# A change to a kernel

A Trainium2 kernel in raw Bass. Each change is traced through the code before it is run; then its result is given, and at the end why.

## The inputs

The reference program's inputs, by name, type and shape:

~~~text
x: float32 [32, 128, 128]
cond_1024: float32 [32, 128]
L0_cond_W_z: float32 [128, 128]
L0_cond_U_z: float32 [128, 128]
L0_cond_C_z: float32 [128, 128]
L0_cond_b_z: float32 [128]
L0_cond_W_r: float32 [128, 128]
L0_cond_U_r: float32 [128, 128]
L0_cond_C_r: float32 [128, 128]
L0_cond_b_r: float32 [128]
L0_cond_W: float32 [128, 128]
L0_cond_U: float32 [128, 128]
L0_cond_C: float32 [128, 128]
L0_cond_b: float32 [128]
L1_cond_router_w: float32 [8, 128]
L1_cond_router_t_w: float32 [8, 128]
L1_cond_router_bias: float32 [8]
L1_cond_sw1: float32 [256, 128]
L1_cond_sw3: float32 [256, 128]
L1_cond_sw2: float32 [128, 256]
L1_cond_rw1: float32 [8, 64, 128]
L1_cond_rw2: float32 [8, 128, 64]
L2_cond_base_up: float32 [128, 128]
L2_cond_base_down: float32 [128, 128]
L2_cond_ln_gamma: float32 [128]
L2_cond_ln_beta: float32 [128]
L2_cond_W1: float32 [128, 128]
L2_cond_bias1: float32 [128]
L2_cond_W2: float32 [128, 4096]
L2_cond_bias2: float32 [4096]
L3_cond_Wx: float32 [128, 128]
L3_cond_Wh: float32 [128, 128]
L3_cond_b: float32 [128]
~~~

## The kernel

This version passes the check below. Parts that the changes do not touch are left out, as marked.

~~~python
import concourse.bass as bass
from concourse import mybir
from contextlib import ExitStack
B, T, D = 32, 128, 128
NE, HR, HS = 8, 64, 256
R = 8
ST = 8
NC = T // ST
CB = ST * B
GB = 16
ROUTER_EPS = 1e-9
LN_EPS = 1e-5
EULER = 2.718281828459045
V_R, V_Z, V_H, V_T, V_B, V_END = 0, 128, 256, 384, 392, 520
# ... lines 15 to 20 left out
M_END = M_RB + 16
A_DOWN, A_UP, A_W1, A_GAMMA, A_BETA, A_BIAS1, A_BIAS2, A_WX, A_WH = 0, 128, 256, 384, 385, 386, 387, 419, 547
A_END = A_WH + 128
K_ID, K_HOT, K_MASK, K_LT = 0, 128, 128 + CB, 128 + CB + GB
K_END = K_LT + NE * NE
A1, B1, A2, B2 = range(4)
def recurrent_stack_kernel(nc, x_t, gru_pack, add_rows, cond_nat, moe_pack, ada_pack, w2_pack, const_pack, out_t):
# ... lines 28 to 30 left out
    with ctx:
# ... lines 32 to 35 left out
        def sem(name):
            return ctx.enter_context(nc.semaphore(name))
# ... lines 38 to 40 left out
        moe = sb("moe", [128, M_END])
        ada = sb("ada", [128, A_END])
# ... lines 43 to 45 left out
        hot = sb("hot", [96, CB], bf16)
        vparts = sb("vparts", [96, V_END], bf16)
# ... lines 48 to 52 left out
        x0_hi, x0_lo = sb("x0_hi", [128, CB], f32r), sb("x0_lo", [128, CB], f32r)
        filler = sb("filler", [128, 256], bf16)
        adapt = sb("adapt", [128, 4, B, R])
        adapt_t = sb("adapt_t", [128, 2, 2, 128])
# ... lines 57 to 59 left out
        neglog, expneg = sb("neglog", [128, 2 * NE]), sb("expneg", [128, 2, 2 * NE])
# ... lines 61 to 65 left out
        x0 = [sb(f"x0_{p}", [128, CB]) for p in range(2)]
        x1 = sb("x1", [128, CB])
        x2 = [sb(f"x2_{p}", [128, CB]) for p in range(2)]
        rnn = [sb(f"rnn{p}", [128, CB]) for p in range(2)]
        yout = [sb(f"yout{p}", [128, CB]) for p in range(2)]
        rgate, zgate, cand = sb("rgate", [128, B]), sb("zgate", [128, B]), sb("cand", [128, B])
        rh, keep, take = sb("rh", [128, B]), sb("keep", [128, B]), sb("take", [128, B])
        shared = sb("shared", [128, 2, CB])
        hid = sb("hid", [128, 4, CB])
# ... lines 75 to 80 left out
        proj = sb("proj", [128, 2, ST, GB])
        mid = sb("mid", [128, CB])
        ps_rh = [bank(f"ps_rh{p}") for p in range(2)]
        ps_z = [bank(f"ps_z{p}") for p in range(2)]
        ps_n = bank("ps_n")
        ps_a, ps_b, ps_c = bank("ps_a"), bank("ps_b"), bank("ps_c")
        s_cond_w, s_gru, s_rows, s_cond, s_moe, s_ada, s_const, s_h30 = (
# ... lines 88 to 91 left out
        y_stored = [sem(f"y_stored{p}") for p in range(2)]
# ... lines 93 to 105 left out
        n_mm, n_ready = sem("rnn_mm"), sem("rnn_ready")
        x_hi_ready, x_lo_ready, x0_hi_ready, x0_lo_ready = (sem(n) for n in ("x_high", "x_low", "x0_high", "x0_low"))
        x0_ready, router_mm, neg_ready, exp_ready, sum_ready, gate_chain, gates_ready = (sem(n) for n in (
            "x0_ready", "router_mm", "neg_logits_ready", "exp_ready", "exp_plus_one_ready", "gates_chain",
            "gates_ready"))
        sw1_mm, sw3_mm, sig_ready, sa_ready, shared_ready = (sem(n) for n in (
            "sw1_mm", "sw3_mm", "sigmoid_ready", "silu_ready", "shared_hidden_ready"))
        even_ready = sem("even_gates_ready")
        wide_ready = sem("gates_wide_half")
        rw1_mm, gelu_ready, gate_tp, hid_ready = (sem(n) for n in (
            "rw1_mm_half", "gelu_half", "gates_transposed_half", "hidden_half"))
        moe_mm, x1_ready = sem("moe_out_mm"), sem("x1_ready")
        u_mm, um_ready, pre_mm, mid_ready = (sem(n) for n in (
# ... lines 119 to 124 stand in the diff
            return slice(s * B, (s + n) * B)
        score, biased, rank = sel[:, 0], sel[:, 1], sel[:, 2]
        by_e = biased.unsqueeze(3).broadcast_to([128, 2, NE, NE])
        by_j = biased.unsqueeze(2).broadcast_to([128, 2, NE, NE])
        above, at_least, beats = pair[:, 0], pair[:, 1], pair[:, 2]
        chosen, picked, scaled_gates, even_gates = (gmask[:, n] for n in range(4))
# ... lines 131 to 139 stand in the diff
        GATE_STEPS, OTHER = 17, 13
        RNN_EARLY = 3
        def RNN_STEP(c, s):
            return c * ST + (s + RNN_EARLY - 3 * ST)
        def run_iterations(iteration, eng):
            for c in range(FIRST_LOOP):
                iteration(c // 2, c % 2)
# ... lines 147 to 154 stand in the diff
        def of_parity(h, p, lag):
            return h + (p - lag) // 2 + 1
        block = ctx.enter_context(nc.Block())
        @block.sync
        def _(sp):
            sp.dma_start(gru[:, 0:G_W], gru_pack[:, 0:G_W]).then_inc(s_cond_w, 16)
            sp.dma_start(xin[0][:, :], x_t[:, 0:CB]).then_inc(x_loaded[0], 16)
            sp.dma_start(gru[:, G_W:G_END], gru_pack[:, G_W:G_END]).then_inc(s_gru, 16)
            sp.dma_start(xin[1][:, :], x_t[:, CB:2 * CB]).then_inc(x_loaded[1], 16)
            sp.dma_start(rnn[1][:, cols(ST - 1)], gru_pack[:, 0:B]).then_inc(s_h30, 16)
            sp.dma_start(ada[:, :], ada_pack).then_inc(s_ada, 16)
            for m in range(4):
                sp.dma_start(w2[:, m], w2_pack[:, m]).then_inc(s_w2[m], 16)
            sp.dma_start(moe[:, :], moe_pack).then_inc(s_moe, 16)
            def iteration(h, p):
                c = 2 * h + p
                if has(c, -1) and not (isinstance(c, int) and c == 0):
                    sp.wait_ge(x0_ready, c)
                    sp.dma_start(xin[1 - p][:, :], x_t[:, bass.ds(c * CB + CB, CB)]).then_inc(x_loaded[1 - p], 16)
                if has(c, 3):
# ... lines 175 to 182 stand in the diff
                pool.wait_ge(x_hi_ready, k + 1)
                pool.tensor_tensor(x_lo[:, :], xin[p][:, :], x_hi[:, :].bitcast(f32),
                                   ALU.subtract).then_inc(x_lo_ready, 1)
            pool.memset(filler[:, :], 0.0).then_inc(s_fill, 1)
            pool.memset(hist[1][:, cols(ST - 1)], 0.0).then_inc(h_zero, 1)
# ... lines 188 to 195 left out
            pool.tensor_scalar(u_scaled[:, 0:2 * D], gru[:, G_U:G_U + 2 * D], 0.5, None, ALU.mult).then_inc(u_ready, 1)
# ... lines 197 to 201 left out
            def iteration(h, p):
                c = 2 * h + p
                if has(c, 1):
                    pool.wait_ge(neg_ready, c)
                    pool.tensor_tensor(expneg[:, 0, :], euler[:, :], neglog[:, :], ALU.pow).then_inc(exp_ready, 1)
                    pool.wait_ge(exp_ready, c)
                    pool.tensor_tensor(expneg[:, 1, :], expneg[:, 0, :], ones_wide[:, :], ALU.add).then_inc(sum_ready, 1)
                if has(c, 0) and has(c, -1):
                    low_x(c + 1, 1 - p)
                if has(c, 1):
                    pool.wait_ge(gate_chain, (c - 1) * (GATE_STEPS - 1) + OTHER + 1)
                    pool.tensor_tensor(even_gates, chosen, wide(other), ALU.mult).then_inc(even_ready, 1)
                if has(c, 3):
                    pool.wait_ge(x2_ready, c - 2)
                    pool.wait_ge(n_ready, c * ST - 2 * ST)
                    need(pool, y_stored[1 - p], 16 * of_parity(h, p, 5))
# ... lines 218 to 229 stand in the diff
            mm(ps_b[0:96, 0:V_B], gru[:, G_COND:G_COND + 96], gru[:, G_C:G_C + V_B], start=True,
               stop=True).then_inc(v_mm, 1)
            keep_warm(WARM_SPLIT // 2)
            pe.wait_ge(ln_dve, LN_OUT)
            pe.wait_ge(s_const, 16)
            nc.tensor.transpose(ps_c[:, 0:B], lnbuf[:, 3, :], ident[0:B, 0:B]).then_inc(ln_tp, 1)
            keep_warm(WARM_SPLIT // 2)
            def high_product(out, w, s_hi, first):
                mm(out, w, s_hi, start=first, stop=False, skip_group_check=True)
            def high_products(out, w_hi, w_lo, s_hi, first):
# ... lines 240 to 272 left out
            def adapter_mm(part_rank):
# ... lines 274 to 281 left out
                last = mm(bank_m[:, r * B:(r + 1) * B], w2[:, m, r, :], adah[:, 3, :], start=True, stop=True)
                if r == R - 1:
                    last.then_inc(w_mm, 1)
            def setup(c, s, slot):
# ... lines 286 to 290 left out
                if c == 0:
                    first = sum(ADAPTER_MM[:2 * s + slot])
                    for part_rank in range(first, first + ADAPTER_MM[2 * s + slot]):
                        adapter_mm(part_rank)
                if (c, s, slot) == (1, 1, 0):
                    pe.wait_ge(w_out, 4)
                    for k, m in enumerate((A1, B2)):
                        for g in range(2):
                            last = nc.tensor.transpose(ps_a[:, (2 * k + g) * 128:(2 * k + g + 1) * 128],
                                                       adapt[:, m, g * GB:(g + 1) * GB, :], ident)
                    last.then_inc(t_mm, 1)
            def group(t, g):
                return t.rearrange("p (t b) -> p t b", b=B)[:, :, g * GB:(g + 1) * GB]
            def down_product(c):
                pe.wait_ge(x1_ready, c - 1)
                mm(ps_a[:, 0:CB], ada[:, A_DOWN:A_DOWN + D], x1[:, :], start=True, stop=False, skip_group_check=True)
            def low_rank(part, src, done):
                for g in range(2):
                    last = mm(ps_a[:, CB + g * 128:CB + (g + 1) * 128], adapt[:, part, g * GB:(g + 1) * GB, :],
                              group(src[:, :], g), start=False, stop=True, skip_group_check=True)
                last.then_inc(done, 1)
            def u_product():
                low_rank(A2, x1, u_mm)
            def v_product():
                low_rank(B1, mid, v_product_mm)
            def add_low_rank(c, masked, k, done):
                pe.wait_ge(masked, c - 1)
                for g in range(2):
                    last = mm(group(ps_a[:, 0:CB], g), adapt_t[:, k, g, :], proj[:, g], start=False, stop=True,
                              skip_group_check=True)
                last.then_inc(done, 1)
            def up_product_of_mid(c):
                pe.wait_ge(mid_ready, c - 1)
                mm(ps_a[:, 0:CB], ada[:, A_UP:A_UP + D], mid[:, :], start=True, stop=False, skip_group_check=True)
            def router(c, p):
                pe.wait_ge(x0_ready, c)
                if isinstance(c, int) and c == 1:
                    pe.wait_ge(s_moe, 16)
                    pe.wait_ge(v_ready, 4)
                for k in range(2):
                    tile = slice(k * 128, (k + 1) * 128)
                    mm(ps_b[:, k * NE:(k + 1) * NE], x0[1 - p][:, tile], moe[:, M_RT:M_RT + NE],
                       start=True, stop=False)
                    last = mm(ps_b[:, k * NE:(k + 1) * NE], hot[:, tile], vparts[:, V_T:V_T + NE],
                              start=False, stop=True)
                last.then_inc(router_mm, 1)
            def up_high(out, part, k):
                w = slice(k * 128, (k + 1) * 128)
                high_products(out[:, part * CB:(part + 1) * CB], up_hi[:, w], up_lo[:, w], x0_hi[:, :], part == 0)
            def up_low(out, part, k):
                return low_product(out[:, part * CB:(part + 1) * CB], up_hi[:, k * 128:(k + 1) * 128], x0_lo[:, :])
            def gates_by_row(half):
                out, wide = (ps_c, ps_b)[half], gates_wide[half]
                for k in range(2):
                    for tile in range(2):
                        last = nc.tensor.transpose(
# ... lines 347 to 365 stand in the diff
                        v_product()
                if has(c, 1):
                    if s == 0:
                        router(c, p)
                    if s == 1:
                        pe.wait_ge(x0_lo_ready, c)
                        up_low(ps_c, 0, 0)
                    if s == 2:
                        up_low(ps_b, 0, 2)
                        up_high(ps_b, 1, 3)
                        up_low(ps_b, 1, 3).then_inc(sw3_mm, 1)
                    if s == 3:
                        pe.wait_ge(sa_ready, c)
                        up_high(ps_c, 0, 4)
                    if s == 4:
# ... lines 381 to 384 left out
                        up_low(ps_b, 1, 7).then_inc(rw1_mm, 1)
                    if s == 5:
                        need(pe, x2_ready, c - 1)
                        moe_down(0, 0)
                        moe_down(0, 1)
                    if s == 6:
                        pe.wait_ge(wide_ready, 2 * c - 1)
                        pe.wait_ge(gelu_ready, 2 * c - 1)
                        gates_by_row(0)
                    if s == 7:
                        pe.wait_ge(hid_ready, 2 * c - 1)
# ... lines 396 to 417 stand in the diff
                if s != ST - RNN_EARLY:
                    second_recurrence(c, p, s)
                if has(c, 1):
                    if s == 0:
                        if isinstance(c, int) and c == 1:
                            pe.wait_ge(up_lo_ready, 2)
                        pe.wait_ge(x0_hi_ready, c)
                        up_high(ps_c, 0, 0)
                        up_high(ps_c, 1, 1)
                    if s == 1:
                        up_low(ps_c, 1, 1).then_inc(sw1_mm, 1)
                        pe.wait_ge(neg_ready, c)
# ... lines 430 to 475 left out
            def iteration(h, p):
                c = 2 * h + p
                for s in range(ST):
                    before = hist[p][:, cols(s - 1)] if s else hist[1 - p][:, cols(ST - 1)]
                    if has(c, 0):
                        if isinstance(c, int) and c * ST + s == 0:
                            pe.wait_ge(h_zero, 1)
                            pe.wait_ge(u_ready, 2)
                        need(pe, h_ready, c * ST + s)
                        mm(ps_rh[p][:, cols(s)], gate_u(0), before, start=False, stop=True,
                           skip_group_check=True).then_inc(r_mm, 1)
                        mm(ps_z[p][:, cols(s)], gate_u(1), before, start=False, stop=True,
                           skip_group_check=True).then_inc(z_mm, 1)
                    slot_a(h, p, c, s)
                    if has(c, 0):
                        pe.wait_ge(rh_ready, c * ST + s + 1)
                        mm(ps_rh[p][:, CB + s * B:CB + (s + 1) * B], gate_u(2), rh[:, :], start=False, stop=True,
# ... lines 493 to 498 stand in the diff
            act.dma_start(rows[:, :], add_rows).then_inc(s_rows, 16)
            act.dma_start(const[:, :], const_pack).then_inc(s_const, 16)
            fn = nc.scalar.activation
            act.wait_ge(s_fill, 1)
            fn(table_load[:, :], filler[0:1, 0:1], ACT.Gelu)
            act.wait_ge(x_loaded[0], 16)
            fn(x_hi[:, :], xin[0][:, :], ACT.Copy).then_inc(x_hi_ready, 1)
            act.wait_ge(s_const, 16)
            fn(hot[:, :], const[0:96, K_HOT:K_HOT + CB], ACT.Copy).then_inc(s_hot, 1)
            act.wait_ge(s_gru, 16)
# ... lines 509 to 518 stand in the diff
                if isinstance(c, int) and c == 0 and s in (4, 5):
                    if s == 4:
                        act.wait_ge(s_moe, 16)
                    part = slice((s - 4) * 512, (s - 3) * 512)
                    fn(up_hi[:, part], moe[:, part], ACT.Copy).then_inc(up_hi_ready, 1)
                if isinstance(c, int) and (c, s) == (0, 1):
# ... lines 525 to 532 stand in the diff
                act.wait_ge(gates_ready, c)
                fn(gates_wide[half][:, :, :, :], gates[:, :, 4 * half:4 * half + 4].unsqueeze(3).broadcast_to(
                    [128, 2, NE // 2, HR]), ACT.Copy).then_inc(wide_ready, 1)
# ... lines 536 to 554 stand in the diff
                    if has(c, 0):
                        act.wait_ge(r_mm, c * ST + s + 1)
                        fn(rgate[:, :], ps_rh[p][:, cols(s)], ACT.Tanh, scale=0.5).then_inc(r_ready, 1)
                        act.wait_ge(z_mm, c * ST + s + 1)
                        fn(zgate[:, :], ps_z[p][:, cols(s)], ACT.Tanh, scale=0.5).then_inc(z_ready, 1)
                    slot_a(c, p, s)
                    if has(c, 0):
                        act.wait_ge(c_mm, c * ST + s + 1)
                        fn(cand[:, :], ps_rh[p][:, CB + s * B:CB + (s + 1) * B], ACT.Tanh).then_inc(cand_ready, 1)
                    if s == ST - RNN_EARLY:
                        slot_b(h, c, p, s)
                    if has(c, 3 if s < ST - RNN_EARLY else 2):
                        k = (s + RNN_EARLY) % ST
# ... lines 568 to 578 stand in the diff
            links = [0]
            def link(ins):
                links[0] += 1
                ins.then_inc(setup_chain, 1)
                dve.wait_ge(setup_chain, links[0])
# ... lines 584 to 618 left out
            def setup(c, s, slot):
                if c == 0 and s in (0, 1) and slot:
                    split_terms(slice(V_T, V_END), ((0, 1), (2,))[s])
                if c == 0 and s in (5, 6) and slot:
                    part = slice((s - 5) * 512, (s - 4) * 512)
# ... lines 624 to 636 left out
            def masked(c, done, out_sem):
                dve.wait_ge(done, c - 1)
                v.tensor_tensor(proj[:, :, :, :].rearrange("p g t b -> p (g t) b"),
                                ps_a[:, CB:2 * CB].rearrange("p (n b) -> p n b", b=GB),
                                mask.unsqueeze(1).broadcast_to([128, 2 * ST, GB]), ALU.mult).then_inc(out_sem, 1)
            def gate_steps(c, steps):
                done = (c - 1) * (GATE_STEPS - 1)
                def after(n):
                    dve.wait_ge(gate_chain, done + n + 1)
                for n in steps:
# ... lines 647 to 690 left out
                    if n == 15:
                        after(14)
                        ins = v.tensor_tensor(scaled_gates, picked, wide(scale), ALU.mult)
                    if n == 16:
                        after(15)
                        dve.wait_ge(even_ready, c)
                        v.tensor_tensor(gates[:, :, :], scaled_gates, even_gates, ALU.add).then_inc(gates_ready, 1)
                    else:
                        ins.then_inc(gate_chain, 1)
            def flat(t):
                return t.rearrange("p k n -> p (k n)")
            def gate_half(c, half):
# ... lines 703 to 727 stand in the diff
                        gate_steps(c, range(12, GATE_STEPS))
# ... lines 729 to 737 stand in the diff
                if has(c, 2):
# ... lines 739 to 757 stand in the diff
                    if s == 4:
                        gate_steps(c, range(9, 12))
                    if s == 6:
                        gate_half(c, 1)
                if s == ST - 1 and has(c, 0):
                    dve.wait_ge(h_ready, c * ST + ST)
                    v.scalar_tensor_tensor(x0[p][:, :], hist[p][:, :], 0.5, xin[p][:, :], ALU.mult,
                                           ALU.add).then_inc(x0_ready, 1)
            def iteration(h, p):
                c = 2 * h + p
                for s in range(ST):
                    g = c * ST + s
                    before = hist[p][:, cols(s - 1)] if s else hist[1 - p][:, cols(ST - 1)]
                    if has(c, 0):
                        dve.wait_ge(r_ready, g + 1)
                        v.scalar_tensor_tensor(rh[:, :], rgate[:, :], 1.0, before, ALU.add,
                                               ALU.mult).then_inc(rh_ready, 1)
                        dve.wait_ge(z_ready, g + 1)
                        v.scalar_tensor_tensor(keep[:, :], zgate[:, :], 1.0, before, ALU.subtract,
                                               ALU.mult).then_inc(keep_ready, 1)
                    slot_a(c, p, s)
                    if has(c, 0):
                        dve.wait_ge(keep_ready, g + 1)
                        dve.wait_ge(cand_ready, g + 1)
                        v.scalar_tensor_tensor(take[:, :], zgate[:, :], 1.0, cand[:, :], ALU.add,
                                               ALU.mult).then_inc(take_ready, 1)
                        dve.wait_ge(take_ready, g + 1)
                        v.scalar_tensor_tensor(hist[p][:, cols(s)], keep[:, :], -0.5, take[:, :], ALU.mult,
# ... lines 786 to 791 stand in the diff
    import concourse.bacc as bacc
    from concourse import mybir as mb
    from concourse.bass_utils import run_bass_kernel_spmd
    a = {k: np.asarray(v) for k, v in inputs.items()}
    n = lambda layer, name: a[f"L{layer}_cond_{name}"]
    f32 = np.float32
    x_t = a["x"].transpose(2, 1, 0).reshape(D, T * B)
    cond_t = a["cond_1024"].T
    gru_pack = np.concatenate(
        [cond_t] * 3 + [n(0, "C_r"), n(0, "C_z"), n(0, "C"), n(1, "router_t_w").T,
# ... lines 802 to 814 left out
    hot = np.zeros((128, CB), f32)
    for part in range(3):
        hot[part * B:(part + 1) * B] = np.tile(np.eye(B, dtype=f32), (1, ST))
    mask = np.repeat(np.eye(GB, dtype=f32), R, axis=0)
# ... lines 819 to 832 left out
~~~

## The check

Each version is built for the chip and then run in the instruction-level simulator with its race detector on. The run must end, and the outputs must be finite and agree with the reference within bounds. A version can fail by a data race, a semaphore race, a deadlock, NaN or inf, wrong values, a read of memory that it has not written, or a refusal by the build. The simulator fills memory that was never written with NaN and refuses most reads of bytes that still belong to an earlier tile.

## Change 1, to the kernel above

~~~diff
--- before.py
+++ after.py
@@ -119,6 +119,9 @@
             "u_mm", "u_masked", "mid_pre_mm", "mid_ready"))
         v_product_mm, vm_ready, ada_mm, x2_ready, y_ready = (sem(n) for n in (
             "v_mm_done", "v_masked", "adapter_out_mm", "x2_ready", "y_ready"))
+        moe_half, x1_half, u_mm_half, um_half, pre_half, mid_half, v_mm_half, vm_half, ada_half, x2_half, y_last = (
+            sem(n) for n in ("moe_out_half", "x1_half", "u_mm_half", "u_masked_half", "mid_pre_half", "mid_half",
+                             "v_mm_half", "v_masked_half", "adapter_out_half", "x2_half", "y_last_step"))
         mask = const[:, K_MASK:K_MASK + GB]
         lt = const[:, K_LT:K_LT + NE * NE].rearrange("p (e j) -> p e j", e=NE)
         def cols(s, n=1):
@@ -131,9 +134,13 @@
         den, den_eps, rden, ok, scale, other = (gst[:, n] for n in range(6))
         def wide(a):
             return a.unsqueeze(2).broadcast_to([128, 2, NE])
+        MOE_BANKS, RNN_BANKS = (ps_a, ps_z[1]), (ps_n, ps_a)
         def has(c, lag):
             return not isinstance(c, int) or 0 <= c - lag < NC
         FIRST_LOOP, LAST_LOOP = 5, 14
+        LAST = NC - 1
+        HALF = (slice(0, CB // 2), slice(CB // 2, CB))
+        HG = CB // 4
         ADAPTER_MM = (0, 0, 0, 0, 2, 3, 2, 2, 2, 3, 2, 4, 2, 4, 2, 4)
         EVACUATE = ((0, 4, 0), (0, 6, 0), (0, 7, 0), (1, 0, 0))
         WARM_START, WARM_SPLIT, WARM = 16, 22, ((4, 5), (0, 3), (1, 2))
@@ -147,8 +154,7 @@
             with eng.Fori(0, (LAST_LOOP + 1 - FIRST_LOOP) // 2) as i:
                 iteration(i + FIRST_LOOP // 2, 1)
                 iteration(i + (FIRST_LOOP + 1) // 2, 0)
-            for c in range(LAST_LOOP + 1, NC + 3):
-                iteration(c // 2, c % 2)
+            iteration(LAST // 2, LAST % 2)
         def need(eng, semaphore, count):
             if not isinstance(count, int) or count > 0:
                 eng.wait_ge(semaphore, count)
@@ -175,8 +181,14 @@
                     sp.wait_ge(y_ready, c - 2)
                     sp.dma_start(out_t[:, bass.ds((c - 3) * CB, CB)], yout[1 - p][:, :]).then_inc(y_stored[1 - p], 16)
             run_iterations(iteration, sp)
-            for p in range(2):
-                sp.wait_ge(y_stored[p], 16 * (NC // 2))
+            iteration(NC // 2, 0)
+            iteration(NC // 2, 1)
+            for count_of, steps in ((y_ready, slice(0, CB - B)), (y_last, slice(CB - B, CB))):
+                sp.wait_ge(count_of, NC if count_of is y_ready else 1)
+                sp.dma_start(out_t[:, LAST * CB + steps.start:LAST * CB + steps.stop],
+                             yout[1][:, steps]).then_inc(y_stored[1], 16)
+            sp.wait_ge(y_stored[0], 16 * (NC // 2))
+            sp.wait_ge(y_stored[1], 16 * (NC // 2 + 1))
         @block.gpsimd
         def _(pool):
             def low_x(k, p):
@@ -218,12 +230,19 @@
                     pool.tensor_tensor(yout[1 - p][:, :], x2[1 - p][:, :], rnn[1 - p][:, :],
                                        ALU.add).then_inc(y_ready, 1)
             run_iterations(iteration, pool)
+            iteration(NC // 2, 0)
+            iteration(NC // 2, 1)
+            pool.wait_ge(x2_half, 2)
+            pool.wait_ge(n_ready, T - 1)
+            pool.wait_ge(y_stored[1], 16 * (NC // 2 - 1))
+            pool.tensor_tensor(yout[1][:, 0:CB - B], x2[1][:, 0:CB - B], rnn[1][:, 0:CB - B],
+                               ALU.add).then_inc(y_ready, 1)
         @block.tensor
         def _(pe):
             mm = nc.tensor.matmul
-            def keep_warm(n):
+            def keep_warm(n, bank_of_zeros=ps_n):
                 for _ in range(n):
-                    mm(ps_n[:, 0:256], filler[:, 0:128], filler[:, :], start=True, stop=True)
+                    mm(bank_of_zeros[:, 0:256], filler[:, 0:128], filler[:, :], start=True, stop=True)
             pe.wait_ge(s_fill, 1)
             keep_warm(WARM_START)
             pe.wait_ge(s_cond_w, 16)
@@ -347,19 +366,18 @@
                             out[:, k * CB + tile * 128:k * CB + (tile + 1) * 128],
                             wide[:, tile, 2 * k:2 * k + 2, :], ident)
                 last.then_inc(gate_tp, 1)
-            def moe_down(k, half):
+            def moe_down(k, half, banks=(ps_a, ps_a)):
                 col, src = (M_SW2 + k * 128, shared[:, k]) if k < 2 else (M_RW2 + (k - 2) * 128, hid[:, k - 2])
                 part = slice(half * 128, (half + 1) * 128)
-                last = mm(ps_a[:, part], moe[:, col:col + 128], src[:, part], start=(k == 0 and half == 0),
+                first = k == 0 and (half == 0 or banks[0] is not banks[1])
+                return mm(banks[half][:, part], moe[:, col:col + 128], src[:, part], start=first,
                           stop=(k == 5), skip_group_check=True)
-                if (k, half) == (5, 1):
-                    last.then_inc(moe_mm, 1)
             def slot_a(h, p, c, s):
                 if isinstance(c, int):
                     setup(c, s, 0)
                 if has(c, 2):
                     if s == 0:
-                        moe_down(5, 1)
+                        moe_down(5, 1).then_inc(moe_mm, 1)
                     if s == 1:
                         u_product()
                     if s == 3:
@@ -396,22 +414,27 @@
                         moe_down(2, 0)
                         moe_down(2, 1)
                         moe_down(3, 0)
+            def rnn_step(q, k, step, out=ps_n):
+                before = rnn[q][:, cols(k - 1)] if k else rnn[1 - q][:, cols(ST - 1)]
+                need(pe, n_ready, step)
+                if isinstance(step, int) and step == 0:
+                    pe.wait_ge(s_h30, 16)
+                mm(out[:, cols(k)], ada[:, A_WH:A_WH + D], before, start=False, stop=True,
+                   skip_group_check=True).then_inc(n_mm, 1)
+            def rnn_input(q, part, out=ps_n):
+                mm(out[:, part], vparts[:, V_B:V_END], hot[:, part], start=True, stop=False,
+                   skip_group_check=True)
+                mm(out[:, part], ada[:, A_WX:A_WX + D], x2[q][:, part], start=False, stop=True,
+                   skip_group_check=True)
             def second_recurrence(c, p, s):
                 if s == ST - RNN_EARLY and has(c, 2):
                     pe.wait_ge(x2_ready, c - 1)
                     need(pe, n_ready, c * ST - 2 * ST)
-                    mm(ps_n[:, 0:CB], vparts[:, V_B:V_END], hot[:, :], start=True, stop=False, skip_group_check=True)
-                    mm(ps_n[:, 0:CB], ada[:, A_WX:A_WX + D], x2[p][:, :], start=False, stop=True,
-                       skip_group_check=True)
+                    rnn_input(p, slice(0, CB))
                 if has(c, 3 if s < ST - RNN_EARLY else 2):
                     k = (s + RNN_EARLY) % ST
                     q = p if s >= ST - RNN_EARLY else 1 - p
-                    before = rnn[q][:, cols(k - 1)] if k else rnn[1 - q][:, cols(ST - 1)]
-                    need(pe, n_ready, RNN_STEP(c, s))
-                    if isinstance(c, int) and RNN_STEP(c, s) == 0:
-                        pe.wait_ge(s_h30, 16)
-                    mm(ps_n[:, cols(k)], ada[:, A_WH:A_WH + D], before, start=False, stop=True,
-                       skip_group_check=True).then_inc(n_mm, 1)
+                    rnn_step(q, k, RNN_STEP(c, s))
             def slot_b(h, p, c, s):
                 if isinstance(c, int):
                     setup(c, s, 1)
@@ -493,6 +516,108 @@
                            skip_group_check=True).then_inc(c_mm, 1)
                     slot_b(h, p, c, s)
             run_iterations(iteration, pe)
+            def step(chunk, k):
+                out = RNN_BANKS[k * 2 // ST] if chunk == LAST else ps_n
+                rnn_step(chunk % 2, k, chunk * ST + k, out)
+            c = NC
+            moe_down(5, 1).then_inc(moe_mm, 1)
+            router(c, 0)
+            step(LAST - 2, 3)
+            pe.wait_ge(x0_hi_ready, c)
+            up_high(ps_c, 0, 0)
+            up_high(ps_c, 1, 1)
+            down_product(c)
+            u_product()
+            pe.wait_ge(x0_lo_ready, c)
+            up_low(ps_c, 0, 0)
+            up_low(ps_c, 1, 1).then_inc(sw1_mm, 1)
+            pe.wait_ge(neg_ready, c)
+            up_high(ps_b, 0, 2)
+            up_high(ps_b, 1, 3)
+            up_low(ps_b, 0, 2)
+            up_low(ps_b, 1, 3).then_inc(sw3_mm, 1)
+            step(LAST - 2, 4)
+            add_low_rank(c, um_ready, 1, pre_mm)
+            step(LAST - 2, 5)
+            up_product_of_mid(c)
+            v_product()
+            step(LAST - 2, 6)
+            for half, read_out in enumerate((sa_ready, shared_ready)):
+                pe.wait_ge(read_out, c)
+                out, k = (ps_c, ps_b)[half], 4 + 2 * half
+                up_high(out, 0, k)
+                up_high(out, 1, k + 1)
+                up_low(out, 0, k)
+                up_low(out, 1, k + 1).then_inc(rw1_mm, 1)
+                if half == 0:
+                    step(LAST - 2, 7)
+            add_low_rank(c, vm_ready, 0, ada_mm)
+            pe.wait_ge(x2_ready, c - 1)
+            pe.wait_ge(n_ready, LAST * ST - ST)
+            rnn_input(0, slice(0, CB))
+            step(LAST - 1, 0)
+            for k in range(2):
+                for half in range(2):
+                    moe_down(k, half, MOE_BANKS)
+            for half in range(2):
+                pe.wait_ge(wide_ready, 2 * c - 1 + half)
+                pe.wait_ge(gelu_ready, 2 * c - 1 + half)
+                gates_by_row(half)
+            step(LAST - 1, 1)
+            pe.wait_ge(hid_ready, 2 * c - 1)
+            for half in range(2):
+                moe_down(2, half, MOE_BANKS)
+                moe_down(3, half, MOE_BANKS)
+            step(LAST - 1, 2)
+            pe.wait_ge(hid_ready, 2 * c)
+            moe_down(4, 0, MOE_BANKS)
+            moe_down(4, 1, MOE_BANKS)
+            pe.wait_ge(hid_ready, 2 * c + 1)
+            moe_down(5, 0, MOE_BANKS).then_inc(moe_half, 1)
+            moe_down(5, 1, MOE_BANKS).then_inc(moe_half, 1)
+            def low_rank_half(h, part, src, ready, done):
+                pe.wait_ge(ready, h + 1)
+                for g in range(2):
+                    last = mm((ps_b, ps_c)[h][:, g * HG:(g + 1) * HG], adapt[:, part, g * GB:(g + 1) * GB, :],
+                              group(src[:, HALF[h]], g), start=(g == 0), stop=True, skip_group_check=True)
+                last.then_inc(done, 1)
+            def add_half(h, base, k, masked_half, done):
+                pe.wait_ge(masked_half, h + 1)
+                for g in range(2):
+                    last = mm(group(base[h][:, 0:CB // 2], g), adapt_t[:, k, g, :],
+                              proj[:, g, h * ST // 2:(h + 1) * ST // 2], start=False, stop=True,
+                              skip_group_check=True)
+                last.then_inc(done, 1)
+            def u_half(h):
+                low_rank_half(h, A2, x1, x1_half, u_mm_half)
+                mm(ps_rh[h][:, 0:CB // 2], ada[:, A_DOWN:A_DOWN + D], x1[:, HALF[h]], start=True, stop=False,
+                   skip_group_check=True)
+            def v_half(h):
+                low_rank_half(h, B1, mid, mid_half, v_mm_half)
+                mm(ps_z[h][:, 0:CB // 2], ada[:, A_UP:A_UP + D], mid[:, HALF[h]], start=True, stop=False,
+                   skip_group_check=True)
+            u_half(0)
+            step(LAST - 1, 3)
+            u_half(1)
+            add_half(0, ps_rh, 1, um_half, pre_half)
+            step(LAST - 1, 4)
+            add_half(1, ps_rh, 1, um_half, pre_half)
+            v_half(0)
+            step(LAST - 1, 5)
+            v_half(1)
+            add_half(0, ps_z, 0, vm_half, ada_half)
+            step(LAST - 1, 6)
+            add_half(1, ps_z, 0, vm_half, ada_half)
+            step(LAST - 1, 7)
+            pe.wait_ge(n_ready, LAST * ST)
+            pe.wait_ge(x2_half, 1)
+            rnn_input(1, HALF[0])
+            step(LAST, 0)
+            pe.wait_ge(x2_half, 2)
+            rnn_input(1, HALF[1], RNN_BANKS[1])
+            for k in range(1, ST):
+                step(LAST, k)
+                keep_warm(1, ps_rh[0])
         @block.scalar
         def _(act):
             act.dma_start(cond[:, :], cond_nat).then_inc(s_cond, 16)
@@ -509,10 +634,23 @@
             fn(gate_hi[:, :], gru[:, G_W:G_U], ACT.Copy).then_inc(gate_hi_ready, 1)
             act.wait_ge(v_mid_ready, 1)
             fn(vparts[32:64, 0:V_T], vtop[32:64, 0:V_T], ACT.Copy).then_inc(v_ready, 1)
+            def high_x0(c, p):
+                act.wait_ge(x0_ready, c)
+                fn(x0_hi[:, :], x0[1 - p][:, :], ACT.Copy).then_inc(x0_hi_ready, 1)
+            def gelu_mid(c):
+                act.wait_ge(pre_mm, c - 1)
+                fn(mid[:, :], ps_a[:, 0:CB], ACT.Gelu).then_inc(mid_ready, 1)
+            def tanh_w1(c):
+                act.wait_ge(sw1_mm, c)
+                fn(shared[:, :, :], ps_c[:, :].rearrange("p (k n) -> p k n", k=2),
+                   ACT.Tanh, scale=0.5).then_inc(sig_ready, 1)
+            def gelu_hidden(c, half):
+                act.wait_ge(rw1_mm, 2 * c - 1 + half)
+                fn(hid[:, 2 * half:2 * half + 2, :], (ps_c, ps_b)[half][:, :].rearrange(
+                    "p (k n) -> p k n", k=2), ACT.Gelu).then_inc(gelu_ready, 1)
             def slot_a(c, p, s):
                 if s == 0 and has(c, 1):
-                    act.wait_ge(x0_ready, c)
-                    fn(x0_hi[:, :], x0[1 - p][:, :], ACT.Copy).then_inc(x0_hi_ready, 1)
+                    high_x0(c, p)
                 if isinstance(c, int) and (c, s) == (0, 2):
                     act.wait_ge(v_mid_ready, 2)
                     fn(vparts[32:64, V_T:], vtop[32:64, V_T:], ACT.Copy).then_inc(v_ready, 1)
@@ -525,8 +663,7 @@
                     act.wait_ge(h2_mm, 1)
                     fn(adah[:, 3, :], ps_c[:, 0:B], ACT.Gelu, bias=ada[:, A_BIAS1:A_BIAS1 + 1]).then_inc(h2_ready, 1)
                 if s == 2 and has(c, 2):
-                    act.wait_ge(pre_mm, c - 1)
-                    fn(mid[:, :], ps_a[:, 0:CB], ACT.Gelu).then_inc(mid_ready, 1)
+                    gelu_mid(c)
                 if s == 6 and has(c, 1):
                     widen(c, 1)
             def widen(c, half):
@@ -536,19 +673,17 @@
             def slot_b(h, c, p, s):
                 if has(c, 1):
                     if s == 1:
-                        act.wait_ge(sw1_mm, c)
-                        fn(shared[:, :, :], ps_c[:, :].rearrange("p (k n) -> p k n", k=2),
-                           ACT.Tanh, scale=0.5).then_inc(sig_ready, 1)
+                        tanh_w1(c)
                     if s in (3, 4):
-                        half = s - 3
-                        act.wait_ge(rw1_mm, 2 * c - 1 + half)
-                        fn(hid[:, 2 * half:2 * half + 2, :], (ps_c, ps_b)[half][:, :].rearrange(
-                            "p (k n) -> p k n", k=2), ACT.Gelu).then_inc(gelu_ready, 1)
+                        gelu_hidden(c, s - 3)
                     if s == 5:
                         widen(c, 0)
                 if s == 1 and has(c, 0) and has(c, -1):
                     act.wait_ge(x_loaded[1 - p], 16 * of_parity(h, p, -1))
                     fn(x_hi[:, :], xin[1 - p][:, :], ACT.Copy).then_inc(x_hi_ready, 1)
+            def rnn_tanh(q, k, step, src=ps_n):
+                act.wait_ge(n_mm, step + 1)
+                fn(rnn[q][:, cols(k)], src[:, cols(k)], ACT.Tanh).then_inc(n_ready, 1)
             def iteration(h, p):
                 c = 2 * h + p
                 for s in range(ST):
@@ -568,11 +703,40 @@
                         q = p if s >= ST - RNN_EARLY else 1 - p
                         if k == 0:
                             need(act, y_ready, c - 3)
-                        act.wait_ge(n_mm, RNN_STEP(c, s) + 1)
-                        fn(rnn[q][:, cols(k)], ps_n[:, cols(k)], ACT.Tanh).then_inc(n_ready, 1)
+                        rnn_tanh(q, k, RNN_STEP(c, s))
                     if s != ST - RNN_EARLY:
                         slot_b(h, c, p, s)
             run_iterations(iteration, act)
+            def step(chunk, k):
+                rnn_tanh(chunk % 2, k, chunk * ST + k, RNN_BANKS[k * 2 // ST] if chunk == LAST else ps_n)
+            def gelu_mid_half(h):
+                act.wait_ge(pre_half, h + 1)
+                fn(mid[:, HALF[h]], ps_rh[h][:, 0:CB // 2], ACT.Gelu).then_inc(mid_half, 1)
+            c = NC
+            high_x0(c, 0)
+            step(LAST - 2, 3)
+            tanh_w1(c)
+            step(LAST - 2, 4)
+            gelu_mid(c)
+            step(LAST - 2, 5)
+            step(LAST - 2, 6)
+            gelu_hidden(c, 0)
+            step(LAST - 2, 7)
+            gelu_hidden(c, 1)
+            step(LAST - 1, 0)
+            widen(c, 0)
+            widen(c, 1)
+            step(LAST - 1, 1)
+            step(LAST - 1, 2)
+            step(LAST - 1, 3)
+            gelu_mid_half(0)
+            step(LAST - 1, 4)
+            gelu_mid_half(1)
+            for k in range(5, ST):
+                step(LAST - 1, k)
+            act.wait_ge(y_ready, NC - 2)
+            for k in range(ST):
+                step(LAST, k)
         @block.vector
         def _(dve):
             v = nc.vector
@@ -703,25 +867,46 @@
                 dve.wait_ge(gate_tp, 2 * c - 1 + half)
                 part = flat(hid[:, 2 * half:2 * half + 2, :])
                 v.tensor_tensor(part, part, (ps_c, ps_b)[half][:, :], ALU.mult).then_inc(hid_ready, 1)
+            def negate_logits(c):
+                dve.wait_ge(router_mm, c)
+                v.tensor_scalar(neglog[:, :], ps_b[:, 0:2 * NE], -1.0, None, ALU.mult).then_inc(neg_ready, 1)
+            def low_x0(c, p):
+                dve.wait_ge(x0_hi_ready, c)
+                v.tensor_tensor(x0_lo[:, :], x0[1 - p][:, :], x0_hi[:, :].bitcast(f32),
+                                ALU.subtract).then_inc(x0_lo_ready, 1)
+            def silu_w1(c):
+                dve.wait_ge(sig_ready, c)
+                v.scalar_tensor_tensor(flat(shared[:, :, :]), flat(shared[:, :, :]), 1.0, ps_c[:, :],
+                                       ALU.add, ALU.mult).then_inc(sa_ready, 1)
+            def times_w3(c):
+                dve.wait_ge(sw3_mm, c)
+                dve.wait_ge(sa_ready, c)
+                v.tensor_tensor(flat(shared[:, :, :]), flat(shared[:, :, :]), ps_b[:, :],
+                                ALU.mult).then_inc(shared_ready, 1)
+            def make_x1(part, p, src, done, count, ready):
+                dve.wait_ge(done, count)
+                v.scalar_tensor_tensor(x1[:, part], src[:, part], 1.0 / 6.0, x0[p][:, part], ALU.mult,
+                                       ALU.add).then_inc(ready, 1)
+            def make_x2(c, p):
+                dve.wait_ge(ada_mm, c - 1)
+                need(dve, y_ready, c - 3)
+                v.scalar_tensor_tensor(x2[p][:, :], x1[:, :], 2.0, ps_a[:, 0:CB], ALU.mult,
+                                       ALU.add).then_inc(x2_ready, 1)
             def slot_a(c, p, s):
                 if isinstance(c, int):
                     setup(c, s, 0)
                 if has(c, 2):
                     if s == 0:
-                        dve.wait_ge(moe_mm, c - 1)
-                        v.scalar_tensor_tensor(x1[:, :], ps_a[:, 0:CB], 1.0 / 6.0, x0[p][:, :], ALU.mult,
-                                               ALU.add).then_inc(x1_ready, 1)
+                        make_x1(slice(0, CB), p, ps_a, moe_mm, c - 1, x1_ready)
+                    if s == 1:
+                        masked(c, u_mm, um_ready)
                 if has(c, 1):
                     if s == 0:
-                        dve.wait_ge(router_mm, c)
-                        v.tensor_scalar(neglog[:, :], ps_b[:, 0:2 * NE], -1.0, None, ALU.mult).then_inc(neg_ready, 1)
+                        negate_logits(c)
                     if s == 2:
                         gate_steps(c, range(0, 3))
                     if s == 3:
-                        dve.wait_ge(sw3_mm, c)
-                        dve.wait_ge(sa_ready, c)
-                        v.tensor_tensor(flat(shared[:, :, :]), flat(shared[:, :, :]), ps_b[:, :],
-                                        ALU.mult).then_inc(shared_ready, 1)
+                        times_w3(c)
                     if s == 4:
                         gate_steps(c, range(6, 9))
                     if s == 5:
@@ -729,9 +914,6 @@
                     if s == 6:
                         dve.wait_ge(gelu_ready, 2 * c - 1)
                         gate_half(c, 0)
-                if has(c, 2):
-                    if s == 1:
-                        masked(c, u_mm, um_ready)
             def slot_b(c, p, s):
                 if isinstance(c, int):
                     setup(c, s, 1)
@@ -739,19 +921,12 @@
                     if s == 3:
                         masked(c, v_product_mm, vm_ready)
                     if s == 4:
-                        dve.wait_ge(ada_mm, c - 1)
-                        need(dve, y_ready, c - 3)
-                        v.scalar_tensor_tensor(x2[p][:, :], x1[:, :], 2.0, ps_a[:, 0:CB], ALU.mult,
-                                               ALU.add).then_inc(x2_ready, 1)
+                        make_x2(c, p)
                 if has(c, 1):
                     if s == 0:
-                        dve.wait_ge(x0_hi_ready, c)
-                        v.tensor_tensor(x0_lo[:, :], x0[1 - p][:, :], x0_hi[:, :].bitcast(f32),
-                                        ALU.subtract).then_inc(x0_lo_ready, 1)
+                        low_x0(c, p)
                     if s == 2:
-                        dve.wait_ge(sig_ready, c)
-                        v.scalar_tensor_tensor(flat(shared[:, :, :]), flat(shared[:, :, :]), 1.0, ps_c[:, :],
-                                               ALU.add, ALU.mult).then_inc(sa_ready, 1)
+                        silu_w1(c)
                         gate_steps(c, range(3, 4))
                     if s == 3:
                         gate_steps(c, range(4, 6))
@@ -786,6 +961,44 @@
                                                ALU.add).then_inc(h_ready, 1)
                     slot_b(c, p, s)
             run_iterations(iteration, dve)
+            c = NC
+            make_x1(slice(0, CB), 0, ps_a, moe_mm, c - 1, x1_ready)
+            negate_logits(c)
+            low_x0(c, 0)
+            masked(c, u_mm, um_ready)
+            silu_w1(c)
+            times_w3(c)
+            gate_steps(c, range(0, 4))
+            masked(c, v_product_mm, vm_ready)
+            gate_steps(c, range(4, 10))
+            make_x2(c, 0)
+            gate_steps(c, range(10, GATE_STEPS))
+            gate_half(c, 0)
+            dve.wait_ge(gate_tp, 2 * c)
+            for k in range(2):
+                v.tensor_tensor(hid[:, 2 + k, :], hid[:, 2 + k, :], ps_b[:, k * CB:(k + 1) * CB],
+                                ALU.mult).then_inc(hid_ready, 1)
+            for h in range(2):
+                make_x1(HALF[h], 1, MOE_BANKS[h], moe_half, h + 1, x1_half)
+            def masked_half(h, done, ready):
+                dve.wait_ge(done, h + 1)
+                v.tensor_tensor(proj[:, :, h * ST // 2:(h + 1) * ST // 2, :],
+                                (ps_b, ps_c)[h][:, 0:2 * HG].rearrange("p (g t b) -> p g t b", g=2, b=GB),
+                                mask.unsqueeze(1).unsqueeze(1).broadcast_to([128, 2, ST // 2, GB]),
+                                ALU.mult).then_inc(ready, 1)
+            for h in range(2):
+                masked_half(h, u_mm_half, um_half)
+            for h in range(2):
+                masked_half(h, v_mm_half, vm_half)
+            for h in range(2):
+                dve.wait_ge(ada_half, h + 1)
+                dve.wait_ge(y_ready, NC - 2)
+                v.scalar_tensor_tensor(x2[1][:, HALF[h]], x1[:, HALF[h]], 2.0, ps_z[h][:, 0:CB // 2], ALU.mult,
+                                       ALU.add).then_inc(x2_half, 1)
+            dve.wait_ge(n_ready, T)
+            dve.wait_ge(x2_half, 2)
+            v.tensor_tensor(yout[1][:, CB - B:CB], x2[1][:, CB - B:CB], rnn[1][:, CB - B:CB],
+                            ALU.add).then_inc(y_last, 1)
 _INPUTS = ["x_t", "gru_pack", "add_rows", "cond_nat", "moe_pack", "ada_pack", "w2_pack", "const_pack"]
 def kernel(**inputs):
     import numpy as np
~~~

### Trace

1. Hunks in order.
 - New semaphores `moe_half` … `y_last`.
 - Constants `MOE_BANKS = (ps_a, ps_z[1])`, `RNN_BANKS = (ps_n, ps_a)`, `LAST = 15`, `HALF` (0:128, 128:256), `HG = 64`.
 - `run_iterations` ends at c = 15.
 - Sync: iterations 16 and 17, then chunk 15 stored as columns 0:224 and 224:256 of `yout[1]`, with new final counts.
 - Pool: iterations 16 and 17, then an add on columns 0:224.
 - Tensor: `keep_warm` and `moe_down` take banks, `rnn_step` and `rnn_input` are factored out, and a hand-written tail uses all the banks.
 - Scalar: helpers and a tail.
 - Vector: helpers, `masked` moved within `slot_a`, a tail, and a last add on `yout[1][:, 224:256]`.

2. Trip counts. NC = 16, so c = 0..4 runs first, the loop covers 5..14, and then `iteration(LAST // 2, LAST % 2)` is c = 15. Sync and Pool add 16 and 17. The three other engines replace 16 onwards by tails. The moved `masked` has s == 1, and no other `slot_a` branch on the Vector engine uses s == 1, so its order is unchanged.

3. Recurrence order. At c = 15 the last second-layer step is RNN_STEP(15,7) = 120 + 7 + 3 - 24 = 106, that is chunk 13, k = 2. Both tails start with `step(LAST - 2, 3)`, step 107, and reach 127, so no step is skipped or repeated. Could PE and ACT block each other? PE issues `add_half(0)` before step (14,4); ACT runs `gelu_mid_half(0)` between (14,3) and (14,4). PE issues `add_half(1)` after (14,4), and ACT runs `gelu_mid_half(1)` after (14,4). PE's `v_half(0)` precedes (14,5) and needs `mid_half` 1, already given. No cycle.

4. Gates at c = 16. The Vector tail runs steps 0–9, `make_x2`, then 10–16. Step 16 waits `even_ready`, which Pool gives in its iteration 16 after `gate_chain` reaches 15·16 + 14, inside steps 10–15. `make_x2` waits `y_ready` 13, which Pool gave in iteration 15. This wait is met. `hid_ready` goes 30 → 31 → 32 → 33, matching PE's `2 * c - 1`, `2 * c` and `2 * c + 1`.

5. Banks for the split expert product. `first = k == 0 and (half == 0 or banks[0] is not banks[1])` starts a group in `ps_a` and another in `ps_z[1]`. The Trainium skill's PSUM page says a starting matmul clears bits over the whole bank; here each bank gets one start, so neither group destroys the other. `ps_a` was last read by `make_x2`, and PE has waited `x2_ready` 15. `ps_z[1]` was read for gate z of chunk 15; PE's `router` waited `x0_ready` 16, later than that. Closed by those two waits.

6. Half-chunk banks. `low_rank_half` writes `ps_b` and `ps_c` columns 0:128, 64 per g, with one start each. `u_half(h)` needs `x1_half`, which the Vector engine raises after its last reads of both banks. `v_half(0)` reuses `ps_b` after `add_half(0)` waited `um_half` 1; `v_half(1)` reuses `ps_c` after `um_half` 2. `ps_z[1]` is restarted in `v_half(1)` after PE saw `x1_half` 2, so `make_x1` has read it. `proj` half 0 is rewritten only after `v_mm_half` 1, whose matmul follows `add_half(0)` on PE; matmuls complete in program order. No collision is left here.

7. Second recurrence banks. `rnn_input(1, HALF[0])` restarts `ps_n` after `n_ready` 120, when ACT has read all of chunk 14. `HALF[1]` goes to `ps_a`, whose last reader, `make_x1(HALF[0])`, was covered by `x1_half`. `RNN_BANKS[k * 2 // ST]` gives `ps_n` for k = 0..3 and `ps_a` for 4..7 on both engines. The new `keep_warm(1, ps_rh[0])` overwrites a bank last read by `gelu_mid_half(0)`, which PE saw through `mid_half` 1. The writes are safe.

8. Reuse of `rnn` and `x2`. ACT's step (14,0) no longer waits `y_ready` itself. It waits `n_mm` from PE, which had waited `x2_ready` 15, raised by `make_x2` after `y_ready` 13; so Pool's read of `rnn[0]` for chunk 12 comes first. ACT waits `y_ready` 14 before chunk 15, and `x2[1]` halves wait the same count. Both orders hold by chains of waits.

9. Stores. In iteration 16 sync runs `sp.wait_ge(y_ready, 14)` and stores chunk 13 from all 256 columns of `yout[1]`, raising `y_stored[1]` from 96 to 112. Iteration 17 stores chunk 14 from `yout[0]`. The two last stores bring `y_stored[1]` to 144 = 16·9, the awaited `NC // 2 + 1`; both are needed for the total, so the final count is sound.

10. Does every writer of `yout[1]` for chunk 15 wait for chunk 13's store? Pool does: `pool.wait_ge(y_stored[1], 16 * (NC // 2 - 1))` is 112. The Vector engine writes columns 224:256 after only `dve.wait_ge(n_ready, T)` and `dve.wait_ge(x2_half, 2)`. Neither names the store.

11. Can a chain supply it? `n_ready` 128 comes from ACT, whose waits in the tail are `n_mm` counts and `y_ready` 14. `y_ready` 14 means Pool has filled `yout[1]` for chunk 13, which is what lets the store begin, not what ends it. PE's waits in that stretch include `n_ready`, `x2_half`, `ada`-path and mask counts; none is a `y_stored`. The Vector engine's own `y_ready` waits stop at `NC - 2` = 14. Pool's iteration 17 waits `y_stored[0]` at 16·(8 - 2 + 1) = 112, chunk 12 in the other buffer. Pool's wait of 112 on `y_stored[1]` precedes the increment of `y_ready` to 16, but only sync waits for 16. Sync does not signal the Vector engine afterwards.

12. So the DMA that reads `yout[1][:, 224:256]` for chunk 13 and the Vector write to those bytes have no ordering edge. The DMA page of the Trainium skill gives the completion semaphore as the way to know a transfer is over; here that increment reaches Pool and sync alone. About two chunks of steps lie between them, so the values would probably be right, yet that gap is only elapsed time.

13. Remaining operands. `masked_half` reads one PSUM input with an SBUF mask; the last Pool add has SBUF operands only; shapes [128,2,4,16] agree. Nothing there fails.

14. Weighing: deadlock, counts and PSUM reuse close, while the Vector write to `yout[1]` lacks an edge from chunk 13's store on every schedule. The forecast is a reported data race on `yout[1]`, with a pass only if the detector accepts separation in time.

Verdict before the run: it fails with a data race (chance of passing: 14 in 100).

### Result

The version failed with a data race.

~~~text
RaceCondition: Single-core race (core 0)
WRITE(yout1) without proper synchronization with prior op READ(yout1) that updates y_stored1 to 112, but this WRITE only waited on y_stored1 >= 96. The prior op is SDMA packets on HWDGE queue of SP (qSPDynamicHW) engines 0,1,2,3,4,5,6,7,8,9,10,11,12,13,14,15 (#38 on engine 0).
Prior Instruction I-131 :  SP DMACopy wait:S[y_ready]>=14 out=[dt.float32@out_dram_set+3328:[[4096, 128], [1, 256]]] in=[dt.float32@yout1_set:[[256, 128], [1, 256]]] queue=qSPDynamicHW mode=Copy oob_is_err=True cce_op=AluOpType.bypass single_packet=False ant_dge_precooked=True  update:S[y_stored1]+=16
Current Instruction I-3754 : DVE TensorTensor wait:S[x2_half]>=2 out=[dt.float32@yout1_set+224:[[256, 128], [1, 32]]] in=[dt.float32@x2_1_set+224:[[256, 128], [1, 32]], dt.float32@rnn1_set+224:[[256, 128], [1, 32]]] op=AluOpType.add  update:S[y_last_step]++1
~~~

## Trying a fix

Steps 10 to 12 found this fault. I-131 is chunk 13's store, started at `y_ready` 14, reading `yout1` and raising `y_stored1` to 112; I-3754 is the Vector add at offset 224, covered only to 96. The Vector engine has to wait for 112 itself, as Pool's tail does.

~~~diff
--- before.py
+++ after.py
@@ -997,4 +997,5 @@
                                        ALU.add).then_inc(x2_half, 1)
             dve.wait_ge(n_ready, T)
+            dve.wait_ge(y_stored[1], 16 * (NC // 2 - 1))
             dve.wait_ge(x2_half, 2)
             v.tensor_tensor(yout[1][:, CB - B:CB], x2[1][:, CB - B:CB], rnn[1][:, CB - B:CB],
~~~

The wait for 112 puts chunk 13's completed store before the Vector write. The next increment of `y_stored[1]`, by the store of columns 0:224, follows `y_ready` 16, which Pool gives only after its own wait for 112; so it comes after the counted increments and cannot race with the new wait. Chunk 13's store needs nothing from this add, so no cycle forms. What remains is a fault hidden in the last stores or in the values. Chance of passing: 93 in 100.

The patched version passed the check.

The run confirms that the new wait cures the race and that the last stores and values pass; the patched version was not run on a chip. The wait adds only the missing order and gives up no part of the change. The cause's "has to wait for 112 itself" is too strong: `dve.wait_ge(y_ready, NC)` would carry Pool's wait of 112 by a chain.

## Why change 1 failed

The Trainium skill's DMA page gives the rule: only the full completion increment tells that a transfer is over. Before the change Pool alone wrote `yout`, and its `need` in iteration 18 gave 16 · 7 for chunk 15.

On a chip the edge is missing too: a late store could send chunk 15's values in chunk 13's last 32 columns. Whether it would occur was not run.

The trace in hindsight. Steps 10 to 12 decided it and hold. The recounts of 112, 144, 254 (15·16 + 14), step 106 and `hid_ready` 33 hold too.

Step 11 has a false clause: ACT's "waits in the tail are `n_mm` counts and `y_ready` 14". The tail's helpers also wait `x0_ready`, `sw1_mm`, `pre_mm`, `rw1_mm`, `gates_ready` and `pre_half`. None is a `y_stored`, so the finding stands. Step 4 partly rests on left-out gate steps.

The result settles step 14's doubt whether the detector accepts separation in time: it does not.

To carry over. When a change gives a buffer another writer, as this tail does by splitting the last write between two engines, check that each writer is ordered, by its own wait or by a chain, after the completion count of the DMA that last read the buffer; a wait on the count that lets the DMA start does not show that it has ended.
